# A change to a kernel

A Trainium2 kernel in Tile for eight cores. Each change is traced through the code before it is run; then its result is given, and at the end why.

## The inputs

From the reference program:

~~~python
kernel_name = 'mk_hybrid_d1_jaxref_r4_1b2991'
~~~

The reference program's inputs, by name, type and shape, before any split over the cores:

~~~text
L0_attn_a_x: bfloat16 [2, 1024, 1024]
L0_attn_a_w_attn: bfloat16 [3072, 1024]
L0_attn_a_w_proj: bfloat16 [1024, 1024]
L0_attn_a_adapter_wte: bfloat16 [10, 1024]
L0_attn_a_gating: bfloat16 [1]
L0_attn_b_Wqk_w: bfloat16 [256, 1024]
L0_attn_b_Wqk_b: bfloat16 [256]
L0_attn_b_Wv_w: bfloat16 [128, 1024]
L0_attn_b_Wv_b: bfloat16 [128]
L0_attn_b_Wo_w: bfloat16 [1024, 128]
L0_attn_b_Wo_b: bfloat16 [1024]
L0_ffn_W_base: bfloat16 [1024, 1024]
L0_ffn_b_base: bfloat16 [1024]
L0_ffn_W_router: bfloat16 [8, 1024]
L0_ffn_b_router: bfloat16 [8]
L0_ffn_lora_A: bfloat16 [8, 1024, 16]
L0_ffn_lora_B: bfloat16 [8, 16, 1024]
~~~

## The kernel

This version passes the check below.

~~~python
import numpy as np
from concourse import bass, mybir
from concourse.kernels.custom_comms.operand import DstId, remote_transfer
from concourse.libnrt import (
    PhysicalAddress,
    get_dma_mask_from_physical,
    logical_to_physical_core_id,
)
F32, BF, F16 = mybir.dt.float32, mybir.dt.bfloat16, mybir.dt.float16
AF = mybir.ActivationFunctionType
ALU = mybir.AluOpType
AX = mybir.AxisListType.X
POOL = mybir.EngineType.Pool
ARMS = 256
THRESH = 115200.0
ALL = [list(range(8))]
def input_shard_spec():
    return {"L0_attn_a_x": ("core_a", None, None)}
def _phys(arm, rank):
    lg = arm.logical % 128
    return logical_to_physical_core_id(
        lg - lg % 8 + rank, arm.node_id_4 & 1, trn_type="TRN2"
    )
def _mask(src, dst, taken, want):
    free = get_dma_mask_from_physical(src, dst) & ~taken
    mine = [e for e in range(16) if free >> e & 1][:want]
    assert len(mine) == want, (src, dst, hex(free))
    return sum(1 << e for e in mine)
def _send(dst_phys, engines, sem, src, dst):
    pa = PhysicalAddress.from_phys(dst_phys)
    return remote_transfer(
        dst_ids=[DstId(rid=pa.rid, pnc=pa.pnc)],
        dma_engine_mask=engines,
        remote_sem=sem,
        src=src,
        dst=dst,
    )
def _consts():
    ident = np.eye(128, dtype=np.float32)
    rot = np.zeros((128, 128), np.float32)
    for m in range(128):
        if m % 32 < 16:
            rot[m + 16, m] = -1.0
        else:
            rot[m - 16, m] = 1.0
    theta = 1.0 / 10000.0 ** (np.arange(0, 32, 2, dtype=np.float32) / 32)
    ang = np.arange(1024, dtype=np.float32)[None, :] * theta[np.arange(128) % 16][:, None]
    blk = (np.arange(128)[:, None] // 32 == np.arange(128)[None, :] // 32)
    onesrow = np.zeros((128, 128), np.float32)
    onesrow[::32] = 1.0
    c16 = np.concatenate([ident, rot, blk.astype(np.float32), onesrow, np.cos(ang), np.sin(ang)], 1)
    inv = np.tile(1.0 / np.arange(1, 9, dtype=np.float32), (128, 1))
    c32 = np.concatenate([ident, np.ones((128, 128), np.float32), inv], 1)
    return c16.astype(np.float16), c32.astype(np.float32)
def kernel(tc, ins, outs):
    nc = tc.nc
    I = {k.replace("L0_", ""): v for k, v in ins.items()}
    out = outs[0]
    c16n, c32n = _consts()
    c16d = nc.inline_tensor(c16n, name="c16")
    c32d = nc.inline_tensor(c32n, name="c32")
    mm = nc.tensor.matmul
    V, S, G, P = nc.vector, nc.scalar, nc.gpsimd, nc.tensor
    pid = nc.partition_id()
    grp = pid % 4
    x = I["attn_a_x"]
    from contextlib import ExitStack
    with ExitStack() as es:
        sb = es.enter_context(tc.sbuf_pool(name="sb", bufs=1))
        ps = es.enter_context(tc.psum_pool(name="ps", bufs=1))
        es1 = ExitStack()
        s1 = es1.enter_context(tc.sbuf_pool(name="s1", bufs=1))
        wk = es1.enter_context(tc.sbuf_pool(name="wk1", bufs=2))
        def T(shape, dt, name):
            return sb.tile(shape, dt, name=name)
        def T1(shape, dt, name):
            return s1.tile(shape, dt, name=name)
        def W(shape, dt, tag, bufs=2):
            return wk.tile(shape, dt, name=tag, tag=tag, bufs=bufs)
        def PA(shape=(128, 512), dt=F32):
            return ps.tile(list(shape), dt, name="A", tag="A", bufs=2)
        def PB(shape=(128, 512), dt=F32):
            return ps.tile(list(shape), dt, name="B", tag="B", bufs=2)
        turn = [0]
        def PX(shape=(128, 512), dt=F32):
            turn[0] ^= 1
            return (PA, PB)[turn[0]](shape, dt)
        def PS():
            return ps.tile([128, 1024], F32, name="S", tag="S", bufs=2)
        c16 = T([128, 512], F16, "c16s")
        cs16 = T1([128, 2048], F16, "cs16")
        c32 = T([128, c32n.shape[1]], F32, "c32s")
        ident, rot = c16[:, 0:128], c16[:, 128:256]
        blk, onesr16 = c16[:, 256:384], c16[:, 384:512]
        cos, sin = cs16[:, 0:1024], cs16[:, 1024:2048]
        ident32, ones32, invk = c32[:, 0:128], c32[:, 128:256], c32[:, 256:264]
        hTa = T1([128, 8, 1024], F16, "hTa")
        waT = T1([128, 8, 768], BF, "waT")
        wan = s1.tile([128, 3, 2, 1024], BF, name="wan", tag="wan")
        xnn = [sb.tile([128, 4, 1024], BF, name=f"xn{h}", tag=f"xn{h}") for h in range(2)]
        xn = [xnn[t // 4][:, t % 4, :] for t in range(8)]
        wa = I["attn_a_w_attn"].rearrange("(s r) c -> s r c", s=3)
        xt_src = x[0]
        SY = nc.sync
        def load_x(t):
            SY.dma_start(out=xn[t], in_=xt_src[t * 128:(t + 1) * 128, :])
        def load_w(s):
            SY.dma_start(out=wan[:, s], in_=wa[s, bass.ds(grp * 256, 256), :].rearrange("(t p) c -> p t c", p=128))
        SY.dma_start(out=c16[:], in_=c16d[:, 0:512])
        load_x(0)
        load_x(1)
        load_x(2)
        load_w(1)
        load_x(3)
        load_w(0)
        SY.dma_start(out=cs16[:], in_=c16d[:, 512:2560])
        load_w(2)
        for t in range(4, 8):
            load_x(t)
        S.preload_act_table_set("natural_log_exp_and_others")
        wte = T1([10, 1024], BF, "wte")
        wr = T([8, 1024], BF, "wr")
        nc.sync.dma_start(out=wte[:], in_=I["attn_a_adapter_wte"][:, :])
        nc.sync.dma_start(out=wr[:], in_=I["ffn_W_router"][:, :])
        gat = T([128, 1], BF, "gat")
        nc.sync.dma_start(out=c32[:], in_=c32d[:, :])
        nc.sync.dma_start(out=gat[:], in_=I["attn_a_gating"][:].rearrange("(o n) -> o n", o=1).to_broadcast([128, 1]))
        wpT = sb.tile([128, 8, 1024], BF, name="wpT", tag="wpf")
        sb0 = sb
        wbT = T([128, 8, 1024], BF, "wbT")
        wqkr = T([128, 8, 256], BF, "wqkr")
        wvr = T([128, 8, 128], BF, "wvr")
        nc.sync.dma_start_transpose(out=wqkr[:], in_=I["attn_b_Wqk_w"][:, :])
        nc.sync.dma_start_transpose(out=wvr[:], in_=I["attn_b_Wv_w"][:, :])
        woN = T([128, 8, 128], BF, "woN")
        nc.sync.dma_start(out=woN[:], in_=I["attn_b_Wo_w"].rearrange("(t p) c -> p t c", p=128))
        bqk = T([1, 256], BF, "bqk")
        nc.sync.dma_start(out=bqk[:], in_=I["attn_b_Wqk_b"].rearrange("(o n) -> o n", o=1))
        bv = T([1, 128], BF, "bv")
        nc.sync.dma_start(out=bv[:], in_=I["attn_b_Wv_b"].rearrange("(o n) -> o n", o=1))
        nc.sync.dma_start_transpose(out=wpT[:], in_=I["attn_a_w_proj"][:, :])
        nc.sync.dma_start_transpose(out=wbT[:], in_=I["ffn_W_base"][:, :])
        xo = T([128, 2, 1024], BF, "xo")
        nc.sync.dma_start(
            out=xo[:], in_=x[0, bass.ds(grp * 256, 256), :].rearrange("(t p) c -> p t c", p=128)
        )
        lA = T([128, 8, 8, 16], BF, "lA")
        for c in range(8):
            nc.sync.dma_start(
                out=lA[:, c], in_=I["ffn_lora_A"][:, c * 128:(c + 1) * 128, :].rearrange("e p r -> p e r")
            )
        lB = T([128, 1024], BF, "lB")
        nc.sync.dma_start(out=lB[:], in_=I["ffn_lora_B"].rearrange("e r o -> (e r) o"))
        bb = T([128, 1024], BF, "bb")
        nc.sync.dma_start(out=bb[:], in_=I["ffn_b_base"].rearrange("(o n) -> o n", o=1).to_broadcast([128, 1024]))
        wob = T([128, 1024], BF, "wob")
        nc.sync.dma_start(out=wob[:], in_=I["attn_b_Wo_b"].rearrange("(o n) -> o n", o=1).to_broadcast([128, 1024]))
        brt = T([128, 8], BF, "brt")
        nc.sync.dma_start(out=brt[:], in_=I["ffn_b_router"].rearrange("(o n) -> o n", o=1).to_broadcast([128, 8]))
        identb = T([128, 128], BF, "identb")
        V.tensor_copy(identb[:], ident)
        onesrow = T([128, 128], BF, "onesrow")
        V.tensor_copy(onesrow[:], onesr16)
        oneb = T([128, 128], BF, "oneb")
        V.memset(oneb[:], 1.0)
        blk4 = T1([128, 32], BF, "blk4")
        V.tensor_copy(blk4[:], blk[:, 0:128:4])
        one1 = T([1, 256], BF, "one1")
        V.memset(one1[:], 1.0)
        eps = T([128, 1], F32, "eps")
        V.memset(eps[:], 1e-5)
        def rsqrt_eps(dst, var):
            S.activation(dst, var, AF.Ln, bias=eps[:])
            S.activation(dst, dst, AF.Exp, scale=-0.5)
        def bn(src, dst):
            st = W([128, 2, 6], F32, "bnst", 4)
            V.bn_stats(st[:, 0, :], src[:, 0:512])
            V.bn_stats(st[:, 1, :], src[:, 512:1024])
            V.bn_aggr(dst, st[:].rearrange("p a b -> p (a b)"))
        hhs, rss, mvs = {}, {}, {}
        def xstat(t):
            mvs[t] = W([128, 2], F32, "mv1", 4)
            bn(xn[t], mvs[t][:])
            rss[t] = W([128, 1], F32, "rs1", 4)
            rsqrt_eps(rss[t][:], mvs[t][:, 1:2])
        def xnorm(t):
            hhs[t] = W([128, 1024], F16, "hh", 2)
            V.tensor_scalar(hhs[t][:], xn[t], mvs[t][:, 0:1], rss[t][:], ALU.subtract, ALU.mult)
        def xtr(t, evac, alloc):
            p = alloc((128, 1024), F16)
            for c in range(8):
                P.transpose(p[:, c * 128:(c + 1) * 128], hhs[t][:, c * 128:(c + 1) * 128], ident)
            evac(hTa[:, :, t * 128:(t + 1) * 128], p[:].rearrange("p (c n) -> p c n", c=8))
        def wtile(s, t, evac):
            p = PA((128, 1024), BF)
            for c in range(8):
                P.transpose(p[:, c * 128:(c + 1) * 128], wan[:, s, t, c * 128:(c + 1) * 128], identb[:])
            col = s * 256 + t * 128
            evac(waT[:, :, col:col + 128], p[:].rearrange("p (c n) -> p c n", c=8))
        qT = T1([128, 2, 1024], F16, "qT")
        kT = T1([128, 2, 1024], F16, "kT")
        vv = T1([128, 8, 256], F16, "vv")
        qkp, qkb = {}, {}
        def qk_mm(h, which, i, half):
            col = which * 256 + i * 128
            cs = slice(512 * h, 512 * h + 512)
            key = (h, which, i)
            if half == 0:
                qkp[key] = PB()
            p = qkp[key]
            for c in range(4 * half, 4 * half + 4):
                mm(p[:], waT[:, c, col:col + 128], hTa[:, c, cs], start=(c == 0), stop=(c == 7))
            if half == 1:
                qkb[key] = W([128, 512], F16, "qb")
                (S.copy, V.tensor_copy)[h](qkb[key][:], p[:])
        def qk_rot(h, which, i):
            cs = slice(512 * h, 512 * h + 512)
            p, qb = qkp[h, which, i], qkb[h, which, i]
            mm(p[:], rot, qb[:], start=True, stop=True)
            t1 = W([128, 512], F16, "t1")
            V.tensor_tensor(t1[:], qb[:], cos[:, cs], ALU.mult)
            t2 = W([128, 512], F16, "t2")
            V.tensor_tensor(t2[:], p[:], sin[:, cs], ALU.mult)
            dst = (qT, kT)[which]
            V.tensor_tensor(dst[:, i, cs], t1[:], t2[:], ALU.add)
        def vproj(t):
            p = PB()
            ts = slice(t * 128, t * 128 + 128)
            for c in range(8):
                mm(p[:, 0:256], hTa[:, c, ts], waT[:, c, 512:768], start=(c == 0), stop=(c == 7))
            V.tensor_copy(vv[:, t, :], p[:, 0:256])
        EN = mybir.EngineType
        man = ExitStack()
        man.enter_context(tc.manual_schedule(engines={EN.PE, EN.Activation, EN.DVE, EN.Pool}))
        xstat(0)
        xnorm(0)
        xstat(1)
        xtr(0, S.copy, PA)
        xnorm(1)
        xstat(2)
        xtr(1, S.copy, PA)
        xnorm(2)
        wtile(1, 0, V.tensor_copy)
        wtile(1, 1, S.copy)
        xtr(2, S.copy, PA)
        xstat(3)
        xnorm(3)
        xtr(3, S.copy, PA)
        wtile(0, 0, V.tensor_copy)
        wtile(0, 1, S.copy)
        for half in range(2):
            qk_mm(0, 1, 0, half)
        for half in range(2):
            qk_mm(0, 0, 0, half)
        wtile(2, 0, V.tensor_copy)
        qk_rot(0, 1, 0)
        wtile(2, 1, S.copy)
        qk_rot(0, 0, 0)
        vproj(0)
        vproj(1)
        wteT = T1([128, 8, 128], BF, "wteT")
        wrT = T([128, 8, 8], BF, "wrT")
        akb = T([128, 2, 128], F16, "akb")
        avb = T([128, 2, 128], F16, "avb")
        def adapter_kv():
            V.memset(wteT[:], 0.0)
            p = PB((128, 1024), BF)
            for c in range(8):
                P.transpose(p[:, c * 16:c * 16 + 10], wte[:, c * 128:(c + 1) * 128], identb[0:10, 0:10])
                P.transpose(p[:, 256 + c * 8:256 + c * 8 + 8], wr[:, c * 128:(c + 1) * 128], identb[0:8, 0:8])
            pv = p[:, 0:128].rearrange("p (c n) -> p c n", c=8)
            for j in range(4):
                V.tensor_copy(wteT[:, :, 32 * j:32 * j + 10], pv[:, :, 0:10])
            V.tensor_copy(wrT[:], p[:, 256:320].rearrange("p (c n) -> p c n", c=8))
            for i in range(2):
                p = PB()
                for c in range(8):
                    mm(p[:, 0:128], waT[:, c, 256 + i * 128:384 + i * 128], wteT[:, c, :], start=(c == 0), stop=(c == 7))
                V.tensor_tensor(akb[:, i, :], p[:, 0:128], blk, ALU.mult)
            p = PB()
            for c in range(8):
                mm(p[:, 0:256], wteT[:, c, :], waT[:, c, 512:768], start=(c == 0), stop=(c == 7))
            for i in range(2):
                V.tensor_tensor(avb[:, i, :], p[:, i * 128:(i + 1) * 128], blk, ALU.mult)
        ya = T1([128, 2, 1024], F16, "ya")
        def adapter(h):
            pa = W([128, 32, 32], F16, "pa", 1)
            V.memset(pa[:], 0.0)
            sa = PS()
            for u in range(4):
                q0 = (4 * h + u) * 128
                for i in range(2):
                    mm(sa[:, (u * 2 + i) * 128:(u * 2 + i + 1) * 128], qT[:, i, q0:q0 + 128], akb[:, i, :],
                       start=True, stop=True)
            sv = sa[:].rearrange("p (g n) -> p g n", n=32)[:, :, 0:10]
            mx = W([128, 32], F32, "amx", 1)
            V.tensor_reduce(mx[:], sv, AX, ALU.max)
            sx = W([128, 32, 10], F32, "asx", 1)
            V.tensor_tensor(sx[:], sv, mx[:].rearrange("p (g o) -> p g o", o=1).to_broadcast([128, 32, 10]), ALU.subtract)
            ex = W([128, 32, 10], F32, "aex", 1)
            S.activation(ex[:], sx[:], AF.Exp, scale=1.0 / 32.0)
            sm = W([128, 32], F32, "asm", 1)
            V.tensor_reduce(sm[:], ex[:], AX, ALU.add)
            rc = W([128, 32], F32, "arc", 1)
            V.reciprocal(rc[:], sm[:])
            rg = W([128, 32], F32, "arg", 1)
            V.tensor_scalar(rg[:], rc[:], gat[:, 0:1], None, ALU.mult)
            V.tensor_tensor(pa[:, :, 0:10], ex[:], rg[:].rearrange("p (g o) -> p g o", o=1).to_broadcast([128, 32, 10]), ALU.mult)
            pat = PB((128, 1024), F16)
            for u in range(4):
                for i in range(2):
                    g0 = (u * 2 + i) * 4
                    P.transpose(pat[:, i * 512 + u * 128:i * 512 + (u + 1) * 128],
                                pa[:, g0:g0 + 4, :].rearrange("p g n -> p (g n)"), ident)
            pas = W([128, 1024], F16, "pas", 1)
            V.tensor_copy(pas[:], pat[:])
            for i in range(2):
                p = PB()
                mm(p[:], avb[:, i, :], pas[:, i * 512:(i + 1) * 512], start=True, stop=True)
                S.copy(ya[:, i, h * 512:(h + 1) * 512], p[:])
        yT = T([128, 4, 2, 256], F16, "yT")
        yA = T([128, 8, 256], F16, "yA")
        kvA = T([128, 4, 1024], F16, "kvA")
        def slow_tiles():
            slow = s1.tile([128, 6144], BF, name="slow", tag="wan")
            mwide, mrow = slow[:, 0:1920], slow[:, 3072:5120].rearrange("p (i q) -> p i q", i=2)
            mt = slow[:, 2048:3072].rearrange("p (t n) -> p t n", t=8)
            G.memset(mwide, 0.0)
            G.affine_select(
                mwide, mwide, pattern=[[-1, 1920]], compare_op=ALU.is_ge, fill=-1e30,
                base=896, channel_multiplier=1,
            )
            G.memset(mt, 0.0)
            return mwide, mt, T1([128, 16, 4], F32, "mxa"), mrow
        def max_pass(i, mwide, mt, mxa, mrow):
            for qt in range(8):
                L = (qt + 1) * 128
                for j in range(4):
                    r = slice(32 * j, 32 * j + 32)
                    s = PS()
                    for k0 in range(0, L, 512):
                        n = min(512, L - k0)
                        mm(s[:, k0:k0 + n], qT[r, i, qt * 128:qt * 128 + 128], kT[r, i, k0:k0 + n],
                           start=True, stop=True)
                    dm = W([128, 1024], BF, "dm", 2)
                    V.tensor_tensor_reduce(
                        dm[:, 0:L], s[:, 0:L], mwide[:, 896 - 128 * qt:896 - 128 * qt + L], 1.0, -1e30,
                        ALU.add, ALU.max, mxa[:, i * 8 + qt, j:j + 1],
                    )
            V.tensor_scalar(mt.rearrange("p t (j n) -> p t j n", n=32)[:, :, :, 0], mxa[:, i * 8:i * 8 + 8, :],
                            -1.0, None, ALU.mult)
            pt = PA((128, 1024), BF)
            for qt in range(8):
                P.transpose(pt[:, qt * 128:qt * 128 + 128], mt[:, qt, :], identb[:])
            V.tensor_copy(mrow[:, i, :], pt[:])
        def attn(i, Q, mrow):
            yp, dp = PA(), PA()
            nkb = 4 * Q + 4
            for kb in range(nkb):
                q0 = max(512 * Q, 128 * kb)
                w = 512 * (Q + 1) - q0
                o = q0 - 512 * Q
                ks = slice(kb * 128, kb * 128 + 128)
                pts = []
                for jj in range(2):
                    s = PS()
                    for j2 in range(2):
                        j = 2 * jj + j2
                        r = slice(32 * j, 32 * j + 32)
                        mm(s[:, j2 * 512:j2 * 512 + w], kT[r, i, ks], qT[r, i, q0:q0 + w], start=True, stop=False)
                        mm(s[:, j2 * 512:j2 * 512 + w], onesrow[r, :], mrow[r, i, q0:q0 + w], start=False, stop=True)
                    pt = W([128, 2, 512], BF, "pt", 7)
                    S.activation(pt[:, :, 0:w], s[:].rearrange("p (j q) -> p j q", j=2)[:, :, 0:w], AF.Exp,
                                 scale=float(32 ** -0.5))
                    if q0 == 128 * kb:
                        G.affine_select(pt[:, :, 0:128], pt[:, :, 0:128], pattern=[[0, 2], [1, 128]],
                                        compare_op=ALU.is_ge, fill=0.0, base=0, channel_multiplier=-1)
                    pts.append(pt)
                for lhs_ones, acc in ((False, yp), (True, dp)):
                    for j in range(4):
                        r = slice(32 * j, 32 * j + 32)
                        l = oneb[:, 0:32] if lhs_ones else vv[:, kb, i * 128 + 32 * j:i * 128 + 32 * j + 32]
                        mm(acc[r, o:512], l, pts[j // 2][:, j % 2, 0:w], start=(kb == 0), stop=(kb == nkb - 1))
            rc = W([128, 512], F32, "rc", 1)
            V.reciprocal(rc[:], dp[:])
            yn = W([128, 512], F32, "ys", 1)
            V.tensor_tensor(yn[:], yp[:], rc[:], ALU.mult)
            cs = slice(512 * Q, 512 * Q + 512)
            G.tensor_tensor(yT[:, 2 * Q:2 * Q + 2, i, :], yn[:].rearrange("p (d q) -> p d q", d=2),
                            ya[:, i, cs].rearrange("p (d q) -> p d q", d=2), ALU.add)
        def attn_fast(i, Q, fill, last=False):
            nkb = 4 * Q + 4
            yp, dp = PA(), PA()
            todo = []
            def av(kb, pts, o, w):
                for acc in (yp, dp):
                    for j in range(4):
                        vc = i * 128 + 32 * j
                        l = oneb[:, 0:32] if acc is dp else vv[:, kb, vc:vc + 32]
                        mm(acc[32 * j:32 * j + 32, o:512], l, pts[j // 2][:, j % 2, 0:w],
                           start=(kb == 0), stop=(kb == nkb - 1))
            for kb in range(nkb):
                q0 = max(512 * Q, 128 * kb)
                w = 512 * (Q + 1) - q0
                pts = []
                for jj in range(2):
                    s = PS()
                    for j2 in range(2):
                        r = slice(64 * jj + 32 * j2, 64 * jj + 32 * j2 + 32)
                        mm(s[:, j2 * 512:j2 * 512 + w], kT[r, i, kb * 128:kb * 128 + 128], qT[r, i, q0:q0 + w],
                           start=True, stop=True)
                    pt = W([128, 2, 512], BF, "pt", 7)
                    S.activation(pt[:, :, 0:w], s[:].rearrange("p (j q) -> p j q", j=2)[:, :, 0:w], AF.Exp,
                                 scale=float(32 ** -0.5))
                    if q0 == 128 * kb:
                        G.affine_select(pt[:, :, 0:128], pt[:, :, 0:128], pattern=[[0, 2], [1, 128]],
                                        compare_op=ALU.is_ge, fill=0.0, base=0, channel_multiplier=-1)
                    pts.append(pt)
                    fill()
                todo.append((kb, pts, q0 - 512 * Q, w))
                if len(todo) > 2:
                    av(*todo.pop(0))
            while todo:
                av(*todo.pop(0))
            yv = yT[:, 2 * Q:2 * Q + 2, i, :]
            rc = W([128, 512], F32, "rc", 1)
            ys = W([128, 512], F32, "ys", 1)
            if last:
                S.activation(rc[:], dp[:], AF.Ln)
                S.activation(rc[:], rc[:], AF.Exp, scale=-1.0)
                V.tensor_tensor(ys[:], yp[:], rc[:], ALU.mult)
                return lambda: V.tensor_tensor(yv, ys[:].rearrange("p (d q) -> p d q", d=2),
                                               ya[:, i, 512 * Q:512 * Q + 512].rearrange("p (d q) -> p d q", d=2), ALU.add)
            V.tensor_copy(rc[:], dp[:])
            V.tensor_copy(ys[:], yp[:])
            V.reciprocal(rc[:], rc[:])
            V.tensor_tensor(yv, ys[:].rearrange("p (d q) -> p d q", d=2), rc[:].rearrange("p (d q) -> p d q", d=2), ALU.mult)
            return lambda: V.tensor_tensor(yv, yv, ya[:, i, 512 * Q:512 * Q + 512].rearrange("p (d q) -> p d q", d=2), ALU.add)
        ec = ExitStack()
        cc = ec.enter_context(tc.collective(replica_groups=ALL, shared_outs=[yA[:], kvA[:]], sems=2, alternate_barrier_sems=True))
        woP = s1.tile([128, 8, 256], BF, name="woP", tag="wan")
        wqk2 = sb.tile([128, 2, 8, 8, 32], BF, name="wqk2", tag="xn0")
        wvo = sb.tile([128, 4096], BF, name="wvo", tag="xn1")
        wq2, wk2 = wqk2[:, 0], wqk2[:, 1]
        wv2 = wvo[:, 0:2048].rearrange("p (c h e) -> p c h e", c=8, h=8)
        woT = wvo[:, 2048:4096].rearrange("p (i o) -> p i o", i=2)
        bias2 = T([1, 3, 8, 32], BF, "bias2")
        def prep_wo():
            G.memset(woP[:], 0.0)
            G.tensor_copy(woP[:].rearrange("p t (h e) -> p t h e", e=32)[:, :, :, 0:16],
                          woN[:].rearrange("p t (h e) -> p t h e", e=16))
        def prep_woT(i):
            p = PB((128, 1024), BF)
            for t in range(8):
                P.transpose(p[:, t * 128:(t + 1) * 128], woP[:, t, i * 128:(i + 1) * 128], identb[:])
            V.tensor_copy(woT[:, i, :], p[:])
        def prep_qk(n):
            raw = wqkr[:].rearrange("p c (h e two) -> p (c h) e two", e=16, two=2)
            w2 = (wq2, wk2)[n]
            G.memset(w2, 0.0)
            G.tensor_copy(w2.rearrange("p c h e -> p (c h) e")[:, :, 0:16], raw[:, :, :, n])
        def prep_v():
            G.memset(wvo[:, 0:2048], 0.0)
            G.tensor_copy(wv2.rearrange("p c h e -> p (c h) e")[:, :, 0:16],
                          wvr[:].rearrange("p c (h e) -> p (c h) e", e=16))
        def prep_b():
            G.memset(bias2[:], 0.0)
            for n in range(2):
                G.tensor_copy(bias2[0:1, n, :, 0:16], bqk[0:1, :].rearrange("p (h e two) -> p h e two", e=16, two=2)[:, :, :, n])
            G.tensor_copy(bias2[0:1, 2, :, 0:16], bv[0:1, :].rearrange("p (h e) -> p h e", e=16))
        nmx = W([128, 2], F32, "nmx", 1)
        okf = T1([1, 1], mybir.dt.int32, "okf")
        def norms(h):
            p = PB()
            cs = slice(512 * h, 512 * h + 512)
            for n, (m, i) in enumerate(((qT, 0), (qT, 1), (kT, 0), (kT, 1))):
                sq = W([128, 512], BF, "sq", 2)
                V.tensor_tensor(sq[:], m[:, i, cs], m[:, i, cs], ALU.mult)
                mm(p[32 * n:32 * n + 32, :], blk4[:], sq[:], start=True, stop=True)
            V.tensor_reduce(nmx[:, h:h + 1], p[:], AX, ALU.max)
        def bound():
            nm1 = W([128, 1], F32, "nm1", 1)
            V.tensor_tensor(nm1[:], nmx[:, 0:1], nmx[:, 1:2], ALU.max)
            p = PB()
            mm(p[0:1, 0:128], nm1[:], ident32, start=True, stop=True)
            nr = W([1, 128], F32, "nr", 1)
            V.tensor_copy(nr[:], p[0:1, 0:128])
            npr = W([1, 64], F32, "npr", 1)
            V.tensor_tensor(npr[:], nr[:, 0:64], nr[:, 64:128], ALU.mult)
            nx = W([1, 1], F32, "nx", 1)
            V.tensor_reduce(nx[:], npr[:], AX, ALU.max)
            V.tensor_scalar(okf[:], nx[:], THRESH, None, ALU.is_le)
        L = lambda f, *a: (lambda: f(*a))
        work = []
        def fill():
            if work:
                work.pop(0)()
        def drain():
            while work:
                work.pop(0)()
        evac4 = (S.copy, PB)
        work += [L(vproj, 2), L(vproj, 3), L(xstat, 4), L(qk_mm, 0, 1, 1, 0), L(qk_mm, 0, 1, 1, 1), L(xnorm, 4), L(xstat, 5),
                 L(qk_mm, 0, 0, 1, 0), L(qk_mm, 0, 0, 1, 1), L(qk_rot, 0, 1, 1), L(xtr, 4, *evac4), L(xnorm, 5)]
        work[:] = [(lambda g=g: [f() for f in g]) for g in (work[0:2], work[2:5], work[5:9], work[9:11], [work[11], L(qk_rot, 0, 0, 1)])]
        work += [(lambda: (xstat(6), xtr(5, *evac4))), (lambda: (xnorm(6), xstat(7), vproj(4))), (lambda: (xtr(6, *evac4), xnorm(7)))]
        fins = [attn_fast(0, 0, fill)]
        drain()
        work += [(lambda: (xtr(7, *evac4), vproj(5))), (lambda: (qk_mm(1, 0, 0, 0), qk_mm(1, 0, 0, 1))), L(vproj, 6),
                 (lambda: (qk_rot(1, 0, 0), vproj(7))), (lambda: (qk_mm(1, 1, 0, 0), qk_mm(1, 1, 0, 1))), L(prep_wo),
                 (lambda: (qk_rot(1, 1, 0), qk_mm(1, 0, 1, 0), qk_mm(1, 0, 1, 1))), L(prep_qk, 1)]
        fins.append(attn_fast(1, 0, fill))
        drain()
        work += [(lambda: (qk_rot(1, 0, 1), qk_mm(1, 1, 1, 0), qk_mm(1, 1, 1, 1))), L(prep_qk, 0), L(qk_rot, 1, 1, 1), L(adapter_kv),
                 L(prep_v), L(prep_b), L(norms, 0), L(prep_woT, 0), L(norms, 1), L(prep_woT, 1), L(adapter, 0), L(bound)]
        fins.append(attn_fast(0, 1, fill))
        drain()
        work += [L(adapter, 1)] + fins
        last = attn_fast(1, 1, fill, True)
        drain()
        last()
        man.close()
        ok = nc.values_load(okf[:], min_val=0, max_val=1)
        with tc.If(ok == 0):
            st = slow_tiles()
            for i in range(2):
                max_pass(i, *st)
                for Q in range(2):
                    attn(i, Q, st[3])
        for arm in tc.SwitchCoreId([POOL], n=ARMS):
            me = arm.logical % 8
            g, ch = me % 4, me - me % 4
            src = _phys(arm, me)
            taken, tr = 0, []
            for d in range(4):
                dst = _phys(arm, ch + d)
                m = _mask(src, dst, taken, 4)
                taken |= m
                tr.append(_send(dst, m, cc.sems[0].sem, yT[:, d], yA[:, 2 * g:2 * g + 2, :]))
            cc.remote_dma_fused(tr)
        cc.wait_inc(cc.sems[0], 16, acquire=[yA[:]])
        es1.close()
        sb = es.enter_context(tc.sbuf_pool(name="s2", bufs=1, reuse_waits="tile"))
        wk = es.enter_context(tc.sbuf_pool(name="wk2", bufs=2, reuse_waits="tile"))
        x1 = sb.tile([128, 2, 1024], F32, name="x1", tag="x13")
        for t in range(2):
            p = PS()
            for n, c in enumerate((0, 2, 4, 6, 1, 3, 5, 7)):
                for o in range(2):
                    mm(p[:, o * 512:(o + 1) * 512], yA[:, c, t * 128:(t + 1) * 128], wpT[:, c, o * 512:(o + 1) * 512],
                       start=(n == 0), stop=(n == 7))
            for o in range(2):
                os_ = slice(o * 512, (o + 1) * 512)
                V.tensor_tensor(x1[:, t, os_], p[:, os_], xo[:, t, os_], ALU.add)
        def lnT(xt, t, hT):
            m2 = W([128, 2], F32, "m2", 2)
            bn(xt, m2[:])
            rs = W([128, 1], F32, "rs", 2)
            rsqrt_eps(rs[:], m2[:, 1:2])
            h = W([128, 1024], F16, "h", 2)
            V.tensor_scalar(h[:], xt, m2[:, 0:1], rs[:], ALU.subtract, ALU.mult)
            p = PX((128, 1024), F16)
            for c in range(8):
                P.transpose(p[:, c * 128:(c + 1) * 128], h[:, c * 128:(c + 1) * 128], ident)
            V.tensor_copy(hT[:, :, t * 128:(t + 1) * 128], p[:].rearrange("p (c n) -> p c n", c=8))
        def ffn(xin, xout, tag):
            hT = W([128, 8, 256], F16, "hT", 2)
            for t in range(2):
                xb = W([128, 1024], F32, "xb", 2)
                G.tensor_tensor(xb[:], xin[:, t, :], bb[:], ALU.add)
                lnT(xin[:, t, :], t, hT)
                ts = slice(t * 128, t * 128 + 128)
                lg = PX()
                for c in range(8):
                    mm(lg[:, 0:8], hT[:, c, ts], wrT[:, c, :], start=(c == 0), stop=(c == 7))
                z = W([128, 8], F32, "z", 2)
                V.tensor_tensor(z[:], lg[:, 0:8], brt[:], ALU.add)
                zs = W([128, 8], F32, "zs", 2)
                V.max(zs[:], z[:])
                cu = W([128, 8], F32, "cu", 2)
                V.tensor_tensor_scan(cu[:], ones32[:, 0:8], zs[:], 0.0, ALU.mult, ALU.add)
                tk = W([128, 8], F32, "tk", 2)
                V.scalar_tensor_tensor(tk[:], cu[:], -1.0, invk, ALU.add, ALU.mult)
                nt = W([128, 1], F32, "nt", 2)
                V.tensor_reduce(nt[:], tk[:], AX, ALU.max, negate=True)
                wx = W([128, 8, 16], F16, "wx", 2)
                V.tensor_scalar(wx[:], z[:].rearrange("p (e o) -> p e o", o=1).to_broadcast([128, 8, 16]), nt[:], 0.0,
                                ALU.add, ALU.max)
                hA = PX()
                mm(hA[:, 0:128], wx[:].rearrange("p e r -> p (e r)"), ident, start=True, stop=True)
                wxT = W([128, 128], F32, "wxT", 2)
                S.copy(wxT[:], hA[:, 0:128])
                hB = PX()
                for c in range(8):
                    mm(hB[:, 0:128], lA[:, c].rearrange("p e r -> p (e r)"), hT[:, c, ts], start=(c == 0), stop=(c == 7))
                hw = W([128, 128], F16, "hw", 2)
                V.tensor_tensor(hw[:], hB[:, 0:128], wxT[:], ALU.mult)
                p = PS()
                for o in range(2):
                    os_ = slice(o * 512, (o + 1) * 512)
                    for c in range(8):
                        mm(p[:, os_], hT[:, c, ts], wbT[:, c, os_], start=(c == 0), stop=False)
                    mm(p[:, os_], hw[:], lB[:, os_], start=False, stop=True)
                    V.tensor_tensor(xout[:, t, os_], p[:, os_], xb[:, os_], ALU.add)
        x2 = T([128, 2, 1024], F32, "x2")
        ffn(x1, x2, "f1")
        hT = W([128, 8, 256], F16, "hT", 2)
        x2b = [W([128, 1024], F32, "xb", 2) for _ in range(2)]
        for t in range(2):
            G.tensor_tensor(x2b[t][:], x2[:, t, :], wob[:], ALU.add)
            lnT(x2[:, t, :], t, hT)
        q2 = T([128, 2, 256], F16, "q2")
        kv = T([128, 1024], F16, "kv")
        for n, w2 in ((1, wk2), (0, wq2)):
            p = PX()
            for i in range(2):
                for c in range(8):
                    mm(p[:, i * 256:(i + 1) * 256], w2[:, c, 4 * i:4 * i + 4, :].rearrange("p h e -> p (h e)"), hT[:, c, :],
                       start=(c == 0), stop=False)
                mm(p[:, i * 256:(i + 1) * 256], bias2[0:1, n, 4 * i:4 * i + 4, :].rearrange("p h e -> p (h e)"), one1[0:1, :],
                   start=False, stop=True)
            dst = kv[:, 0:512] if n == 1 else q2[:].rearrange("p i q -> p (i q)")
            S.copy(dst, p[:])
        p = PX()
        for t in range(2):
            for c in range(8):
                mm(p[:, t * 256:(t + 1) * 256], hT[:, c, t * 128:(t + 1) * 128], wv2[:, c].rearrange("p h e -> p (h e)"),
                   start=(c == 0), stop=False)
            mm(p[:, t * 256:(t + 1) * 256], one1[0:1, 0:128], bias2[0:1, 2].rearrange("p h e -> p (h e)"),
               start=False, stop=True)
        V.tensor_copy(kv[:, 512:1024], p[:])
        for arm in tc.SwitchCoreId([POOL], n=ARMS):
            me = arm.logical % 8
            g, ch = me % 4, me - me % 4
            src = _phys(arm, me)
            taken, tr = 0, []
            for d in range(4):
                dst = _phys(arm, ch + d)
                m = _mask(src, dst, taken, 4)
                taken |= m
                tr.append(_send(dst, m, cc.sems[1].sem, kv[:, :], kvA[:, g, :]))
            cc.remote_dma_fused(tr)
        cc.wait_inc(cc.sems[1], 16, acquire=[kvA[:]])
        ec.close()
        mxb = T([128, 4, 4], F32, "mxb")
        mtb = T([128, 4, 128], BF, "mtb")
        G.memset(mtb[:], 0.0)
        mrb = T([128, 2, 256], BF, "mrb")
        y2 = T([128, 2, 256], F16, "y2")
        for i in range(2):
            for qt in range(2):
                for j in range(4):
                    r = slice(32 * j, 32 * j + 32)
                    s = PS()
                    for kk in range(4):
                        mm(s[:, kk * 256:(kk + 1) * 256], q2[r, i, qt * 128:qt * 128 + 128],
                           kvA[r, kk, i * 256:(i + 1) * 256], start=True, stop=True)
                    V.tensor_reduce(mxb[:, i * 2 + qt, j:j + 1], s[:], AX, ALU.max, negate=True)
            V.tensor_copy(mtb[:, 2 * i:2 * i + 2, :].rearrange("p t (j n) -> p t j n", n=32)[:, :, :, 0], mxb[:, 2 * i:2 * i + 2, :])
            pt = PX((128, 1024), BF)
            for qt in range(2):
                P.transpose(pt[:, qt * 128:qt * 128 + 128], mtb[:, 2 * i + qt, :], identb[:])
            V.tensor_copy(mrb[:, i, :], pt[:, 0:256])
        for i in range(2):
            yp, dp = PX(), PX()
            for kk in range(4):
                pts = []
                for jj in range(2):
                    s = PS()
                    for j2 in range(2):
                        j = 2 * jj + j2
                        r = slice(32 * j, 32 * j + 32)
                        for tt in range(2):
                            c0 = j2 * 512 + tt * 256
                            mm(s[:, c0:c0 + 256], kvA[r, kk, i * 256 + tt * 128:i * 256 + tt * 128 + 128], q2[r, i, :],
                               start=True, stop=False)
                            mm(s[:, c0:c0 + 256], onesrow[r, :], mrb[r, i, :], start=False, stop=True)
                    pt = W([128, 2, 512], BF, "pt", 7)
                    S.activation(pt[:].rearrange("p a b -> p (a b)"), s[:], AF.Exp)
                    pts.append(pt)
                for lhs_ones, acc in ((False, yp), (True, dp)):
                    for tt in range(2):
                        for j in range(4):
                            r = slice(32 * j, 32 * j + 32)
                            vo = 512 + tt * 256 + i * 128 + 32 * j
                            l = oneb[:, 0:32] if lhs_ones else kvA[:, kk, vo:vo + 32]
                            mm(acc[r, 0:256], l, pts[j // 2][:, j % 2, tt * 256:(tt + 1) * 256],
                               start=(kk == 0 and tt == 0), stop=(kk == 3 and tt == 1))
            rc = W([128, 512], F32, "rc", 2)
            V.reciprocal(rc[:, 0:256], dp[:, 0:256])
            V.scalar_tensor_tensor(y2[:, i, :], yp[:, 0:256], float(128 ** -0.5), rc[:, 0:256], ALU.mult, ALU.mult)
        x3 = sb.tile([128, 2, 1024], F32, name="x3", tag="x13")
        for t in range(2):
            p = PS()
            for i in range(2):
                for o in range(2):
                    mm(p[:, o * 512:(o + 1) * 512], y2[:, i, t * 128:(t + 1) * 128], woT[:, i, o * 512:(o + 1) * 512],
                       start=(i == 0), stop=(i == 1))
            for o in range(2):
                os_ = slice(o * 512, (o + 1) * 512)
                V.tensor_tensor(x3[:, t, os_], p[:, os_], x2b[t][:, os_], ALU.add)
        x4 = T([128, 2, 1024], BF, "x4")
        ffn(x3, x4, "f2")
        fin = [sb0.tile([128, 8, 1024], BF, name="fin0", tag="wpf"), T([128, 8, 1024], BF, "fin1")]
        ov = out.rearrange("b (g t p) c -> t (b g) p c", g=4, p=128)
        with tc.collective(replica_groups=ALL, shared_outs=[fin[0][:], fin[1][:]], sems=2, alternate_barrier_sems=True) as cc:
            for t in range(2):
                for arm in tc.SwitchCoreId([POOL], n=ARMS):
                    me = arm.logical % 8
                    src, dst = _phys(arm, me), _phys(arm, 0)
                    cc.remote_dma_fused([_send(dst, get_dma_mask_from_physical(src, dst), cc.sems[t].sem, x4[:, t, :], fin[t][:, me, :])])
            for arm in tc.SwitchCoreId([POOL], n=ARMS):
                me = arm.logical % 8
                if me == 0:
                    dst = _phys(arm, 0)
                    n = sum(bin(get_dma_mask_from_physical(_phys(arm, r), dst)).count("1") for r in range(8))
                    for t in range(2):
                        cc.wait_inc(cc.sems[t], n, acquire=[fin[t][:]])
        with tc.If(pid == 0):
            for t in range(2):
                for r in range(8):
                    eng = nc.sync if r % 2 == 0 else nc.scalar
                    eng.dma_start(out=ov[t, r], in_=fin[t][:, r, :])
~~~

## The check

Each version is built for the chip and then run in the instruction-level simulator with its race detector on. The run must end, and the outputs must be finite and agree with the reference within bounds. A version can fail by a data race, a semaphore race, a deadlock, NaN or inf, wrong values, a read of memory that it has not written, or a refusal by the build. The simulator fills memory that was never written with NaN and refuses most reads of bytes that still belong to an earlier tile. Tile gives a tile its slot at its first write; tiles of one tag take their slots in the order in which the code first writes them, while other ready work may be reordered; a deadlock over slots is found when the kernel is built.

## Change 1, to the kernel above

~~~diff
--- before.py
+++ after.py
@@ -178,9 +178,19 @@
             V.bn_stats(st[:, 1, :], src[:, 512:1024])
             V.bn_aggr(dst, st[:].rearrange("p a b -> p (a b)"))
         hhs, rss, mvs = {}, {}, {}
-        def xstat(t):
-            mvs[t] = W([128, 2], F32, "mv1", 4)
-            bn(xn[t], mvs[t][:])
+        def xstat(*ts):
+            sts = []
+            for n, t in enumerate(ts):
+                st = W([128, 2, 6], F32, "bnst", 4)
+                sts.append(st)
+                mvs[t] = W([128, 2], F32, "mv1", 4)
+                V.bn_stats(st[:, 0, :], xn[t][:, 0:512])
+                if n:
+                    xrstd(ts[n - 1], sts[n - 1])
+                V.bn_stats(st[:, 1, :], xn[t][:, 512:1024])
+            return lambda: xrstd(ts[-1], sts[-1])
+        def xrstd(t, st):
+            V.bn_aggr(mvs[t][:], st[:].rearrange("p a b -> p (a b)"))
             rss[t] = W([128, 1], F32, "rs1", 4)
             rsqrt_eps(rss[t][:], mvs[t][:, 1:2])
         def xnorm(t):
@@ -192,7 +202,7 @@
                 P.transpose(p[:, c * 128:(c + 1) * 128], hhs[t][:, c * 128:(c + 1) * 128], ident)
             evac(hTa[:, :, t * 128:(t + 1) * 128], p[:].rearrange("p (c n) -> p c n", c=8))
         def wtile(s, t, evac):
-            p = PA((128, 1024), BF)
+            p = (PA if s == 2 else PB)((128, 1024), BF)
             for c in range(8):
                 P.transpose(p[:, c * 128:(c + 1) * 128], wan[:, s, t, c * 128:(c + 1) * 128], identb[:])
             col = s * 256 + t * 128
@@ -232,22 +242,24 @@
         EN = mybir.EngineType
         man = ExitStack()
         man.enter_context(tc.manual_schedule(engines={EN.PE, EN.Activation, EN.DVE, EN.Pool}))
-        xstat(0)
+        e1 = xstat(0, 1)
         xnorm(0)
-        xstat(1)
+        e1()
+        e2 = xstat(2)
+        xnorm(1)
+        e2()
         xtr(0, S.copy, PA)
-        xnorm(1)
-        xstat(2)
         xtr(1, S.copy, PA)
+        wtile(1, 0, S.copy)
+        e3 = xstat(3)
         xnorm(2)
-        wtile(1, 0, V.tensor_copy)
-        wtile(1, 1, S.copy)
+        e3()
+        wtile(1, 1, V.tensor_copy)
         xtr(2, S.copy, PA)
-        xstat(3)
         xnorm(3)
+        wtile(0, 0, V.tensor_copy)
         xtr(3, S.copy, PA)
-        wtile(0, 0, V.tensor_copy)
-        wtile(0, 1, S.copy)
+        wtile(0, 1, V.tensor_copy)
         for half in range(2):
             qk_mm(0, 1, 0, half)
         for half in range(2):
@@ -272,33 +284,39 @@
             for j in range(4):
                 V.tensor_copy(wteT[:, :, 32 * j:32 * j + 10], pv[:, :, 0:10])
             V.tensor_copy(wrT[:], p[:, 256:320].rearrange("p (c n) -> p c n", c=8))
+        def adapter_k():
             for i in range(2):
                 p = PB()
                 for c in range(8):
                     mm(p[:, 0:128], waT[:, c, 256 + i * 128:384 + i * 128], wteT[:, c, :], start=(c == 0), stop=(c == 7))
                 V.tensor_tensor(akb[:, i, :], p[:, 0:128], blk, ALU.mult)
+        def adapter_v():
             p = PB()
             for c in range(8):
                 mm(p[:, 0:256], wteT[:, c, :], waT[:, c, 512:768], start=(c == 0), stop=(c == 7))
             for i in range(2):
                 V.tensor_tensor(avb[:, i, :], p[:, i * 128:(i + 1) * 128], blk, ALU.mult)
         ya = T1([128, 2, 1024], F16, "ya")
-        def adapter(h):
+        ad = {}
+        def adapter1(h):
             pa = W([128, 32, 32], F16, "pa", 1)
             V.memset(pa[:], 0.0)
-            sa = PS()
+            sa = PB()
             for u in range(4):
                 q0 = (4 * h + u) * 128
                 for i in range(2):
-                    mm(sa[:, (u * 2 + i) * 128:(u * 2 + i + 1) * 128], qT[:, i, q0:q0 + 128], akb[:, i, :],
-                       start=True, stop=True)
-            sv = sa[:].rearrange("p (g n) -> p g n", n=32)[:, :, 0:10]
+                    mm(sa[:, (u * 2 + i) * 40:(u * 2 + i + 1) * 40], qT[:, i, q0:q0 + 128],
+                       akb[:, i, :].rearrange("p (j n) -> p j n", n=32)[:, :, 0:10], start=True, stop=True)
+            sv = sa[:, 0:320].rearrange("p (g n) -> p g n", n=10)
             mx = W([128, 32], F32, "amx", 1)
             V.tensor_reduce(mx[:], sv, AX, ALU.max)
             sx = W([128, 32, 10], F32, "asx", 1)
             V.tensor_tensor(sx[:], sv, mx[:].rearrange("p (g o) -> p g o", o=1).to_broadcast([128, 32, 10]), ALU.subtract)
             ex = W([128, 32, 10], F32, "aex", 1)
             S.activation(ex[:], sx[:], AF.Exp, scale=1.0 / 32.0)
+            ad[h] = pa, ex
+        def adapter2(h):
+            pa, ex = ad[h]
             sm = W([128, 32], F32, "asm", 1)
             V.tensor_reduce(sm[:], ex[:], AX, ALU.add)
             rc = W([128, 32], F32, "arc", 1)
@@ -306,6 +324,8 @@
             rg = W([128, 32], F32, "arg", 1)
             V.tensor_scalar(rg[:], rc[:], gat[:, 0:1], None, ALU.mult)
             V.tensor_tensor(pa[:, :, 0:10], ex[:], rg[:].rearrange("p (g o) -> p g o", o=1).to_broadcast([128, 32, 10]), ALU.mult)
+        def adapter3(h):
+            pa, ex = ad[h]
             pat = PB((128, 1024), F16)
             for u in range(4):
                 for i in range(2):
@@ -314,10 +334,13 @@
                                 pa[:, g0:g0 + 4, :].rearrange("p g n -> p (g n)"), ident)
             pas = W([128, 1024], F16, "pas", 1)
             V.tensor_copy(pas[:], pat[:])
+            ad[h] = pas
+        def adapter4(h):
+            pas = ad[h]
             for i in range(2):
                 p = PB()
                 mm(p[:], avb[:, i, :], pas[:, i * 512:(i + 1) * 512], start=True, stop=True)
-                S.copy(ya[:, i, h * 512:(h + 1) * 512], p[:])
+                V.tensor_copy(ya[:, i, h * 512:(h + 1) * 512], p[:])
         yT = T([128, 4, 2, 256], F16, "yT")
         yA = T([128, 8, 256], F16, "yA")
         kvA = T([128, 4, 1024], F16, "kvA")
@@ -388,16 +411,16 @@
             cs = slice(512 * Q, 512 * Q + 512)
             G.tensor_tensor(yT[:, 2 * Q:2 * Q + 2, i, :], yn[:].rearrange("p (d q) -> p d q", d=2),
                             ya[:, i, cs].rearrange("p (d q) -> p d q", d=2), ALU.add)
-        def attn_fast(i, Q, fill, last=False):
+        def attn_fast(i, Q, fill, prev=None):
             nkb = 4 * Q + 4
-            yp, dp = PA(), PA()
+            acc = []
             todo = []
             def av(kb, pts, o, w):
-                for acc in (yp, dp):
+                for n in range(2):
                     for j in range(4):
                         vc = i * 128 + 32 * j
-                        l = oneb[:, 0:32] if acc is dp else vv[:, kb, vc:vc + 32]
-                        mm(acc[32 * j:32 * j + 32, o:512], l, pts[j // 2][:, j % 2, 0:w],
+                        l = oneb[:, 0:32] if n else vv[:, kb, vc:vc + 32]
+                        mm(acc[n][32 * j:32 * j + 32, o:512], l, pts[j // 2][:, j % 2, 0:w],
                            start=(kb == 0), stop=(kb == nkb - 1))
             for kb in range(nkb):
                 q0 = max(512 * Q, 128 * kb)
@@ -417,25 +440,25 @@
                                         compare_op=ALU.is_ge, fill=0.0, base=0, channel_multiplier=-1)
                     pts.append(pt)
                     fill()
+                if kb == 0:
+                    if prev:
+                        prev()
+                    acc += [PA(), PA()]
+                    yp, dp = acc
                 todo.append((kb, pts, q0 - 512 * Q, w))
                 if len(todo) > 2:
                     av(*todo.pop(0))
             while todo:
                 av(*todo.pop(0))
             yv = yT[:, 2 * Q:2 * Q + 2, i, :]
-            rc = W([128, 512], F32, "rc", 1)
-            ys = W([128, 512], F32, "ys", 1)
-            if last:
+            def unit_end():
+                rc = W([128, 512], F32, "rc", 1)
                 S.activation(rc[:], dp[:], AF.Ln)
                 S.activation(rc[:], rc[:], AF.Exp, scale=-1.0)
-                V.tensor_tensor(ys[:], yp[:], rc[:], ALU.mult)
-                return lambda: V.tensor_tensor(yv, ys[:].rearrange("p (d q) -> p d q", d=2),
-                                               ya[:, i, 512 * Q:512 * Q + 512].rearrange("p (d q) -> p d q", d=2), ALU.add)
-            V.tensor_copy(rc[:], dp[:])
-            V.tensor_copy(ys[:], yp[:])
-            V.reciprocal(rc[:], rc[:])
-            V.tensor_tensor(yv, ys[:].rearrange("p (d q) -> p d q", d=2), rc[:].rearrange("p (d q) -> p d q", d=2), ALU.mult)
-            return lambda: V.tensor_tensor(yv, yv, ya[:, i, 512 * Q:512 * Q + 512].rearrange("p (d q) -> p d q", d=2), ALU.add)
+                V.tensor_tensor(yv, yp[:].rearrange("p (d q) -> p d q", d=2), rc[:].rearrange("p (d q) -> p d q", d=2), ALU.mult)
+            def add_adapter():
+                V.tensor_tensor(yv, yv, ya[:, i, 512 * Q:512 * Q + 512].rearrange("p (d q) -> p d q", d=2), ALU.add)
+            return unit_end, add_adapter
         ec = ExitStack()
         cc = ec.enter_context(tc.collective(replica_groups=ALL, shared_outs=[yA[:], kvA[:]], sems=2, alternate_barrier_sems=True))
         woP = s1.tile([128, 8, 256], BF, name="woP", tag="wan")
@@ -446,7 +469,6 @@
         woT = wvo[:, 2048:4096].rearrange("p (i o) -> p i o", i=2)
         bias2 = T([1, 3, 8, 32], BF, "bias2")
         def prep_wo():
-            G.memset(woP[:], 0.0)
             G.tensor_copy(woP[:].rearrange("p t (h e) -> p t h e", e=32)[:, :, :, 0:16],
                           woN[:].rearrange("p t (h e) -> p t h e", e=16))
         def prep_woT(i):
@@ -457,7 +479,6 @@
         def prep_qk(n):
             raw = wqkr[:].rearrange("p c (h e two) -> p (c h) e two", e=16, two=2)
             w2 = (wq2, wk2)[n]
-            G.memset(w2, 0.0)
             G.tensor_copy(w2.rearrange("p c h e -> p (c h) e")[:, :, 0:16], raw[:, :, :, n])
         def prep_v():
             G.memset(wvo[:, 0:2048], 0.0)
@@ -490,6 +511,9 @@
             nx = W([1, 1], F32, "nx", 1)
             V.tensor_reduce(nx[:], npr[:], AX, ALU.max)
             V.tensor_scalar(okf[:], nx[:], THRESH, None, ALU.is_le)
+        G.memset(woP[:], 0.0)
+        G.memset(wqk2[:, 0], 0.0)
+        G.memset(wqk2[:, 1], 0.0)
         L = lambda f, *a: (lambda: f(*a))
         work = []
         def fill():
@@ -499,25 +523,34 @@
             while work:
                 work.pop(0)()
         evac4 = (S.copy, PB)
-        work += [L(vproj, 2), L(vproj, 3), L(xstat, 4), L(qk_mm, 0, 1, 1, 0), L(qk_mm, 0, 1, 1, 1), L(xnorm, 4), L(xstat, 5),
-                 L(qk_mm, 0, 0, 1, 0), L(qk_mm, 0, 0, 1, 1), L(qk_rot, 0, 1, 1), L(xtr, 4, *evac4), L(xnorm, 5)]
-        work[:] = [(lambda g=g: [f() for f in g]) for g in (work[0:2], work[2:5], work[5:9], work[9:11], [work[11], L(qk_rot, 0, 0, 1)])]
-        work += [(lambda: (xstat(6), xtr(5, *evac4))), (lambda: (xnorm(6), xstat(7), vproj(4))), (lambda: (xtr(6, *evac4), xnorm(7)))]
-        fins = [attn_fast(0, 0, fill)]
-        drain()
-        work += [(lambda: (xtr(7, *evac4), vproj(5))), (lambda: (qk_mm(1, 0, 0, 0), qk_mm(1, 0, 0, 1))), L(vproj, 6),
-                 (lambda: (qk_rot(1, 0, 0), vproj(7))), (lambda: (qk_mm(1, 1, 0, 0), qk_mm(1, 1, 0, 1))), L(prep_wo),
-                 (lambda: (qk_rot(1, 1, 0), qk_mm(1, 0, 1, 0), qk_mm(1, 0, 1, 1))), L(prep_qk, 1)]
-        fins.append(attn_fast(1, 0, fill))
-        drain()
-        work += [(lambda: (qk_rot(1, 0, 1), qk_mm(1, 1, 1, 0), qk_mm(1, 1, 1, 1))), L(prep_qk, 0), L(qk_rot, 1, 1, 1), L(adapter_kv),
-                 L(prep_v), L(prep_b), L(norms, 0), L(prep_woT, 0), L(norms, 1), L(prep_woT, 1), L(adapter, 0), L(bound)]
-        fins.append(attn_fast(0, 1, fill))
-        drain()
-        work += [L(adapter, 1)] + fins
-        last = attn_fast(1, 1, fill, True)
-        drain()
-        last()
+        def seq(*fs):
+            return lambda: [f() for f in fs]
+        def qkm(*a):
+            return seq(L(qk_mm, *a, 0), L(qk_mm, *a, 1))
+        def xst(t):
+            xstat(t)()
+        adds = []
+        def unit(i, Q, prev):
+            end, add = attn_fast(i, Q, fill, prev)
+            adds.append(add)
+            drain()
+            return end
+        work += [seq(L(vproj, 2), L(xst, 4)), seq(L(vproj, 3), L(xnorm, 4)), seq(qkm(0, 1, 1), L(xst, 5)),
+                 seq(L(xtr, 4, *evac4), L(xnorm, 5)), seq(qkm(0, 0, 1), L(xst, 6)),
+                 seq(L(qk_rot, 0, 1, 1), L(xtr, 5, *evac4)), L(xnorm, 6), seq(L(qk_rot, 0, 0, 1), L(xst, 7))]
+        end = unit(0, 0, None)
+        work += [seq(L(xtr, 6, *evac4), L(xnorm, 7)), L(vproj, 4), seq(L(xtr, 7, *evac4), L(vproj, 5)), qkm(1, 0, 0), L(vproj, 6),
+                 seq(L(qk_rot, 1, 0, 0), qkm(1, 1, 0)), L(vproj, 7), L(qk_rot, 1, 1, 0)]
+        end = unit(1, 0, end)
+        work += [L(prep_wo), qkm(1, 0, 1), L(prep_qk, 1), seq(L(qk_rot, 1, 0, 1), qkm(1, 1, 1)), L(prep_qk, 0), L(qk_rot, 1, 1, 1),
+                 L(adapter_kv), L(adapter_k), L(adapter_v), L(adapter1, 0), L(norms, 0), L(adapter2, 0), L(adapter3, 0),
+                 L(norms, 1), L(adapter4, 0), L(bound)]
+        end = unit(0, 1, end)
+        work += [L(prep_b), L(adapter1, 1), L(prep_v), L(prep_woT, 0), L(adapter2, 1), L(prep_woT, 1), L(adapter3, 1), L(adapter4, 1),
+                 adds[0], adds[1], adds[2]]
+        end = unit(1, 1, end)
+        end()
+        adds[3]()
         man.close()
         ok = nc.values_load(okf[:], min_val=0, max_val=1)
         with tc.If(ok == 0):
~~~

### Trace

1. Inventory, in diff order.
- `xstat(*ts)` and `xrstd`: tags bnst, mv1 and rs1 (4 slots each).
- `wtile`: tag B unless s == 2.
- Opening sequence: reordered, with different evacuation engines.
- `adapter_kv` becomes three functions. `adapter` becomes four, with `sa` in tag B holding 320 columns; the `ya` copy moves to VectorE.
- `attn_fast`: accumulators (tag A) are allocated after block 0, `prev()` runs there, and `unit_end` uses Ln/Exp.
- Memsets of `woP` (tag wan) and of both `wqk2` halves (tag xn0) are hoisted.
- Work lists are rebuilt around `unit`.

2. Statistics. `xstat(0, 1)` at n=0 writes both halves of st0. At n=1 it writes st1's first half, calls `xrstd(0, st0)`, then writes st1's second half. `xnorm(0)` follows with `mvs[0]` and `rss[0]` present. `e1()` aggregates tile 1 before `xnorm(1)`. `e2` and `e3` run before `xnorm(2)` and `xnorm(3)`. `xst(t)` calls the returned lambda at once. Does a later tile's statistic get used unfinished? Tiles 4, 5 and 6 have xst in trips 1, 3 and 5 and xnorm in trips 2, 4 and 7. Tile 7 has xst in trip 8 and xnorm in the next unit. Every order is correct, and at most two mv1 tiles are live.

3. hh has two slots. xnorm 0 and 1 fill both, then xtr 0 and 1 read them before xnorm 2. Later the order is xtr 4, xnorm 5, xtr 5, xnorm 6, xtr 6, xnorm 7, xtr 7. Never more than two are live.

4. Opening PSUM. A takes xtr 0..3, then wtile(2,0) and (2,1). B takes wtile(1,0), (1,1), (0,0), (0,1), then the two qk tiles. Each transpose tile is evacuated in its own call. `qk_rot(0,1,0)` and `qk_rot(0,0,0)` finish both qk tiles before `vproj(0)`. `wtile` writes 1024 bf16 columns, 2 KiB, one bank. `identb` is copied earlier.

5. Unit (0,0), eight fills, eight items. Does tag B lock up? Trip 3 makes a = qk(0,1,1), live until its rotation in trip 6. Trip 4 makes b = xtr 4, freed by its S.copy. Trip 5 makes c = qk(0,0,1) while a is live. Under strict rotation c would want a's slot, whose release lies behind c on the in-order PE. Slots however come from a free pool as tiles are released, so c takes b's slot. Trip 6 rotates a, then xtr 5 takes that slot while c lives. Trip 8 rotates c. Two live at most, so no cycle. The two qb tiles for a and c also fit two slots.

6. Same unit: `av(0)` first runs at kb=2, and `vproj(2)` and `vproj(3)` are issued in trips 1 and 2, ahead of av(2) and av(3). The PA pair comes after kb 0, when wtile(2,*) has been evacuated.

7. Unit (1,0): trip 1 xtr 6, trip 3 xtr 7, trip 4 qk(1,0,0), all of `hTa` 512..1023 then being written. Trip 5 vproj 6, trip 6 rotates the first and makes qk(1,1,0), trip 7 vproj 7 beside it, trip 8 rotates. Again two B tiles. Its operands qT and kT for i=1, first half, come from trips 6 and 8 of the previous unit.

8. Unit (0,1): sixteen fills, sixteen items. i=0 second-half qT and kT were rotated in unit (1,0). The i=1 second halves are rotated in trips 4 and 6, before `norms(1)` and before unit (1,1). `vv` 4..7 are ready.

9. Accumulator turnover. Is a PA tile requested while the previous pair still waits for readers? At kb 0 `prev()` issues ACT Ln on dp, Exp, and the DVE multiply on yp; only then are `acc += [PA(), PA()]` formed, and their first matmul comes at kb=2. The previous unit's `while todo` has issued all its matmuls. The readers precede the reuse on every queue; no circle. `yp, dp = acc` is local to each call, so the closure holds its own tiles.

10. `unit_end` on values: rc = exp(-ln(dp)), dp a positive sum with the diagonal kept, every column written by kb 0. The old `last` branch used the same formula. Both functions lie in the preloaded natural_log_exp set. The multiply has one PSUM input and one SBUF input; legal. yT is fp16 before the add, as three of four units were.

11. `adds` order. adds[0..2] are items 9..11 in unit (1,1). `adapter4(1)` is item 8, so `ya` second half exists. `end` of unit (0,1) runs after two fills, before trip 11, so yv exists for adds[2]. `end()` precedes `adds[3]()`.

12. Adapter scores. The moving operand is [128, 4, 10] with 32-element steps; 40 output columns at (u*2+i)*40, the last ending at 320 of 512, one bank. Each group is a single start/stop matmul, so cleared bits lose nothing, as the Trainium skill's PSUM page says only bits are cleared, not data. Group index g = (u*2+i)*4+j matches `pa[:, g0:g0+4, :]`. Does a 2-D output against a 3-D moving operand fail? Counts agree, 40 and 40; no printed line demands equal rank. This leaves a small doubt.

13. Adapter buffers: pa, aex and pas have one slot. adapter3(0) and adapter4(0) finish in unit (0,1), adapter1(1) starts in unit (1,1). `adapter_kv`, `adapter_k`, `adapter_v` precede adapter1(0). GpSimd never touches PSUM here; `V.tensor_copy` to `ya` is legal.

14. Hoisted memsets. woP's first write needs `wan` free: all six wtile calls were issued earlier. wqk2's needs xn 0..3 free: xnorm 3 was issued earlier. The copies write elements 0..15 of 32 and nothing else touches the remainder, so the padding stays zero. `wvo` is first written by prep_v in unit (1,1), after xnorm 7, and prep_woT(0) follows it. woP is last read by prep_woT(1), ahead of `slow` in the same tag.

15. Pool tag "ys" is now used only in the slow path, tag rc in both; no space grows. Collective sections are unchanged, and yT is complete before the send.

16. Forecast: no fault was established. The riskiest access is c in tag B at trip 5, closed by xtr 4's evacuation and the free slot pool; next is the 3-D moving operand. The change should pass.

Verdict before the run: it passes the check (chance of passing: 85 in 100).

### Result

The version passed the check.

## Why change 1 passed

A near version deadlocked:

~~~text
concourse.bass_interp.DeadlockException: Deadlock detected!
Tile B_334 (needed by I-335, InstMatmult from kernel.py::207) is waiting for a slot of tag 'B' (without tag= or offset=, a tile's tag is its name) of pool 'ps' (bufs=2); all of that tag's slots are held by B_312, B_323.
Tile woP_398 (needed by I-404, InstMemset from kernel.py::514) is waiting for a slot of tag 'wan' of pool 's1' (bufs=1); all of that tag's slots are held by wan_118.
If the tiles on a line above must be live at the same time, raise bufs= for their tag or give some of them another tag.
[cut]
~~~

From that version to this one:

~~~diff
--- before.py
+++ after.py
@@ -203,5 +203,5 @@
             evac(hTa[:, :, t * 128:(t + 1) * 128], p[:].rearrange("p (c n) -> p c n", c=8))
         def wtile(s, t, evac):
-            p = PB((128, 1024), BF)
+            p = (PA if s == 2 else PB)((128, 1024), BF)
             for c in range(8):
                 P.transpose(p[:, c * 128:(c + 1) * 128], wan[:, s, t, c * 128:(c + 1) * 128], identb[:])
~~~

The easiest break is tag `B`, two slots, in the opening sequence. `qk_mm(0, 1, 0, half)` and `qk_mm(0, 0, 0, half)` each take a `PB()` tile in `qkp`. Both tiles stay live until `qk_rot(0, 1, 0)` and `qk_rot(0, 0, 0)` reuse and read them. Between the projections and the first rotation stands `wtile(2, 0, V.tensor_copy)`. The order is fixed by `tc.manual_schedule` with PE among its engines.

`p = (PA if s == 2 else PB)((128, 1024), BF)` sends that call to tag `A`. There the earlier `xtr` tiles are each evacuated by a copy, and the first attention accumulators are allocated only after block 0.

The near version had `p = PB((128, 1024), BF)` for every `s`. Its message names a transpose inside `wtile`, whose tile B_334 waits while B_312 and B_323 hold both slots. The one line that differs changes only the calls with `s == 2`, and the last two `PB()` tiles written before `wtile(2, 0, ...)` are the two projection tiles. The numbers agree: each gap is 11, which is one projection's `B` tile, eight matmuls, `qb` tile and copy. Their rotations stand later on PE than the waiting transpose, so the wait closes on itself. The second line of the message follows from it: `wan` still has readers in the blocked `wtile(2, ...)` calls, so the hoisted `G.memset(woP[:], 0.0)` cannot take that tag's single slot. The rule comes from the message and the checker's stated slot rule. The failure is found at build, so nothing reaches a chip.

The trace in hindsight. The forecast was right. The weak place is step 4: it lists which tiles go to `A` and `B` and notes that both rotations precede `vproj(0)`, but never asks what a third `B` tile at `wtile(2, 0, ...)` would do, although both projection tiles are then live. Step 16 therefore names the trip 5 projection as the riskiest access and misses the place where the near version stopped. Step 14 counts all six `wtile` calls as issued before the `woP` memset; that holds because the last two can get slots in `A`. Step 5 reasoned soundly that at most two `B` tiles live in unit (0,0). Step 12 left a doubt about the three-dimensional moving operand with ten of every 32 columns; the build and the run accept it in the simulator.

To carry over. When a manually ordered PE sequence moves transposes to another two-slot PSUM tag, count the tiles of that tag still awaiting a later PE instruction at each new allocation, especially between a projection and its rotation.
